# A change to a kernel

A Trainium2 kernel in raw Bass. Each change is traced through the code before it is run; then its result is given, and at the end why.

## The inputs

From the reference program:

~~~python
kernel_name = 'mk_flamingo_gated_d1_seqx_r2_7133c5'
~~~

The reference program's inputs, by name, type and shape:

~~~text
x: float32 [16, 256, 512]
ctx_1024: float32 [16, 256, 512]
g_xattn: float32 [1]
g_ffn: float32 [1]
L0_xattn_igate_kernel: float32 [1536, 8]
L0_xattn_igate_bias: float32 [8]
L0_xattn_fgate_kernel: float32 [1536, 8]
L0_xattn_fgate_bias: float32 [8]
L0_ffn_w_gate: float32 [2048, 512]
L0_ffn_w_up: float32 [2048, 512]
L0_ffn_w_down: float32 [512, 2048]
~~~

## The kernel

This version passes the check below. Parts that the changes do not touch are left out, as marked.

~~~python
from contextlib import ExitStack
import concourse.bass as bass
from concourse import mybir
F32 = mybir.dt.float32
F16 = mybir.dt.float16
BF16 = mybir.dt.bfloat16
ALU = mybir.AluOpType
ACT = mybir.ActivationFunctionType
AX_X = mybir.AxisListType.X
P = 128
MAGIC32 = 12582912.0
MAGIC16 = 1536.0
# ... lines 13 to 17 left out
STAT_K, RSTD_K, Q_K = 4, 2, 2
# ... lines 19 to 29 stand in the diff
    CH = 512
    NC = FF // CH
# ... lines 32 to 34 left out
    assert T == 2 and KD == 4 and NC == 4 and NH == 8 and KF == 16 and B % 2 == 0
    with ExitStack() as stack:
        def sb(name, shape, dt):
            return stack.enter_context(nc.sbuf_tensor(name, shape, dt))
        def psum(name, shape, dt):
            return stack.enter_context(nc.psum_tensor(name, shape, dt))
        def sem(name):
# ... lines 42 to 62 stand in the diff
        wprod = sb("wprod", [P, 3], F32)
# ... lines 64 to 67 left out
        mv = sb("mv", [P, T, 2], F32)
        lnv = sb("lnv", [P, T], F32)
        rstd = sb("rstd", [P, T], F32)
        q = sb("q", [P, T, D], F32)
        qT = [sb(f"qT{i}", [P, KD, S], F32) for i in range(2)]
        cT = [sb(f"cT{i}", [P, KD, S], F32) for i in range(2)]
# ... lines 74 to 98 left out
        x2 = [sb(f"x2_{i}", [P, T, D], F32) for i in range(2)]
# ... lines 100 to 111 left out
        xm = ysq
# ... lines 113 to 119 stand in the diff
        hmax = sb("hmax", [P, T], F32)
        hm1 = sb("hm1", [P, T], F32)
# ... lines 122 to 128 stand in the diff
        tp = psum("tp", [P, 512], F32)
# ... lines 130 to 144 stand in the diff
        gp_passed, dve_passed, pe_passed = sem("gp_passed"), sem("dve_passed"), sem("pe_passed")
        stat_step = sem("stat_step")
        rstd_step = sem("rstd_step")
# ... lines 148 to 166 left out
        g_full = sem("g_full")
        u_full = sem("u_full")
        g_free = sem("g_free")
        r2_ready = sem("r2_ready")
        h_done = sem("h_done")
# ... lines 172 to 175 left out
        def at(n, *batches):
            return isinstance(n, int) and n in batches
# ... lines 178 to 190 left out
        def token_use(n):
            return 10 if at(n, 0) else ITER * LAST + 7 if at(n, LAST) else ITER * n + 9
# ... lines 193 to 198 left out
        def alone(eng, passed):
# ... lines 200 to 207 stand in the diff
            step(None, 0, 1, 1)
# ... lines 209 to 213 left out
            step(LAST - 1, LAST, None, 0)
# ... lines 215 to 237 stand in the diff
                        sp.wait_ge(x2_ready[t], n - 1)
                sp.dma_start(xs[par][:, :, :], x[bass.ds(n, 1), :, :].rearrange("o (t p) d -> p (o t) d", p=P)).then_inc(x_in[par], 16)
                sp.dma_start(cx[par][:, :, :], ctx_in[bass.ds(n, 1), :, :].rearrange("o (t p) d -> p (o t) d", p=P)).then_inc(c_in[par], 16)
# ... lines 241 to 250 stand in the diff
                        store(b - 1, 1)
                    store(b, 0)
                if m is not None and n is not None and not at(m, LAST):
                    load(m + 1, 1 - par)
            schedule(sp, step)
            store(LAST, 1)
            for t in range(T):
                sp.wait_ge(out_done[t], 16 * B)
        @block.gpsimd
        def _(gp):
            nc.gpsimd.memset(ident[:, :], 0.0).then_inc(consts, 1)
            gp.wait_ge(consts, 1)
            nc.gpsimd.affine_select(out=ident[:, :], in_=ident[:, :], compare_op=ALU.not_equal, fill=1.0,
                                    base=0, pattern=[[-1, P]], channel_multiplier=1).then_inc(consts, 1)
            nc.gpsimd.memset(eps_ln[:, :], LN_EPS).then_inc(consts, 1)
            nc.gpsimd.memset(upper[:, :], 1.0).then_inc(consts, 1)
            nc.gpsimd.memset(ones[:, :], 1.0).then_inc(consts, 1)
            nc.gpsimd.memset(zeros8[:, :], 0.0).then_inc(consts, 1)
            for i in range(2):
# ... lines 270 to 300 stand in the diff
                        dv = dmat[:, 2 * p + e, 0:3:2, :]
                        nc.gpsimd.affine_select(out=dv, in_=dv, compare_op=ALU.is_ge, fill=0.0, base=0,
                                                pattern=[[0, 2], [1, P]], channel_multiplier=-1).then_inc(d_ready, 1)
                    if p == 1:
                        gp.wait_ge(c_in[npar], loads_of(n, npar))
                        if not at(n, 0):
                            gp.wait_ge(tp_full, head_use(n - 1, NP - 1) + 1)
# ... lines 308 to 345 stand in the diff
                if not (isinstance(k, int) and k < 2):
                    act.wait_ge(h_done, k - 1)
                nc.scalar.activation(relu[:, c % 2, :], gb[c % 2][:, :], ACT.Relu).then_inc(g_free, 1)
                act.wait_ge(g_free, k + 1)
                nc.scalar.activation(relu[:, c % 2, :], relu[:, c % 2, :], ACT.Square).then_inc(r2_ready, 1)
            def columns(m, i, dst, t):
                act.wait_ge(a_full[t], column_use(m, i) + 1)
                nc.scalar.activation(dst[:, :, t * P:(t + 1) * P],
                                     ab[t][:, :].rearrange("p (k s) -> p k s", s=P), ACT.Copy).then_inc(a_free[t], 1)
            def hidden_cols(b, t):
                act.wait_ge(a_full[0], hidden_use(b, t) + 1)
                if not (at(b, 0) and t == 0):
                    act.wait_ge(y_full, 2 * b + t)
                nc.scalar.activation(hqT[:, 0:KF // 2, :], abh[0].rearrange("p (k s) -> p k s", s=P), ACT.Copy,
                                     bias=-MAGIC16).then_inc(a_free[0], 1)
            def tokens(n, npar):
                for t in range(T):
                    act.wait_ge(a_full[t], token_use(n) + 1)
                    nc.scalar.activation(xqT[npar][:, t, :, :], abh[t][:, 0:D].rearrange("p (k s) -> p k s", s=P), ACT.Copy,
                                         bias=-MAGIC16).then_inc(a_free[t], 1)
# ... lines 366 to 368 left out
            def exponentials(n, p, npar):
                act.wait_ge(a_full[p % 2], exponent_use(n, p // 2) + 1)
                for e in range(2):
# ... lines 372 to 374 left out
                    last = nc.scalar.activation(dmat[:, hd, 2, :], eb[:, P:S], ACT.Exp, bias=a[npar][:, 1, hd:hd + 1])
                last.then_inc(a_free[p % 2], 1)
            def heads(n, p):
# ... lines 378 to 380 left out
                nc.scalar.activation(ysb[:, :, 2 * p:2 * p + 2, :],
                                     tp[:, 0:T * 2 * VW].rearrange("p (t e v) -> p t e v", t=T, e=2),
                                     ACT.Copy).then_inc(tp_free, 1)
            def rstd_of(variances, logs, out_tile, step_sem, base):
                nc.scalar.activation(logs, variances, ACT.Ln, bias=eps_ln[:, :]).then_inc(step_sem, 1)
                act.wait_ge(step_sem, base + 1)
                nc.scalar.activation(out_tile, logs, ACT.Exp, scale=-0.5).then_inc(step_sem, 1)
            def step(b, n, m, par):
                npar = 1 - par
                prev = b is not None and not at(b, 0)
# ... lines 391 to 440 stand in the diff
                if n is not None:
                    heads(n, 3)
                    act.wait_ge(tp_free, head_use(n, NP - 1) + 1)
# ... lines 444 to 456 stand in the diff
                    act.wait_ge(rms_step, 2 * n + 1)
# ... lines 458 to 472 stand in the diff
                    act.wait_ge(ln2_step, LN2_K * n + 12)
                    nc.scalar.activation(xq[:, 1, :], xm[:, 1, :], ACT.Copy, scale=qs[:, 1:2], bias=MAGIC16).then_inc(xq_ready, 1)
                if m is not None:
                    act.wait_ge(gate_step, GATE_K * m + 1)
                    nc.scalar.activation(eabs[:, :, :], nabs[:, :, :], ACT.Exp).then_inc(gate_act, 1)
                    act.wait_ge(gate_act, 2 * m + 1)
# ... lines 479 to 496 stand in the diff
        def _(dve):
            def weight_scale(m):
                base = WINV[m] - 3
                dve.wait_ge(total_done, m + 1)
                nc.vector.tensor_reduce(wmean[:, m:m + 1], yb[:, 0:4], axis=AX_X, op=ALU.add).then_inc(winv_step, 1)
                dve.wait_ge(winv_step, base + 1)
                nc.vector.tensor_scalar(wmean[:, m:m + 1], wmean[:, m:m + 1], 1.0 / (FF * D), QUANT_EPS,
                                        ALU.mult, ALU.max).then_inc(winv_step, 1)
                dve.wait_ge(winv_step, base + 2)
# ... lines 506 to 532 stand in the diff
                dve.wait_ge(u_full, k + 1)
                nc.vector.tensor_tensor(h[t][:, c * CH:(c + 1) * CH], relu[:, c % 2, :], ub[c % 2][:, :],
                                        ALU.mult).then_inc(h_done, 1)
            def hidden_max(b, t, part):
                split = (3, 2)[t]
                first, last = ((0, split), (split, NC))[part]
                dve.wait_ge(h_done, 8 * b + 4 * t + last)
                nc.vector.tensor_reduce(hmaxes[:, t, part:part + 1], h[t][:, first * CH:last * CH], axis=AX_X, op=ALU.max,
                                        apply_absolute_value=True).then_inc(quant_step, 1)
            def quantise_hidden(b, t, par):
# ... lines 543 to 547 left out
                nc.vector.tensor_scalar(hm1[:, t:t + 1], hmax[:, t:t + 1], c3[par][:, t:t + 1], QUANT_EPS,
                                        ALU.mult, ALU.max).then_inc(quant_step, 1)
# ... lines 550 to 552 left out
                nc.vector.tensor_scalar(hqs[:, t:t + 1], rhm[:, t:t + 1], c3[par][:, t:t + 1], 127.0,
# ... lines 554 to 560 stand in the diff
                    nc.vector.tensor_scalar(hq[:, half], h[t][:, half], hqs[:, t:t + 1], MAGIC16, ALU.mult, ALU.add).then_inc(quant_step, 1)
                nc.vector.tensor_scalar(dq[:, t:t + 1], hm1[:, t:t + 1], wprod[:, 2:3], None, ALU.mult).then_inc(quant_step, 1)
            def hidden_cols(b, t):
                dve.wait_ge(a_full[1], hidden_use(b, t) + 1)
                if not (at(b, 0) and t == 0):
                    dve.wait_ge(y_full, 2 * b + t)
                nc.vector.tensor_scalar(hqT[:, KF // 2:KF, :], abh[1].rearrange("p (k s) -> p k s", s=P), MAGIC16, None,
                                        ALU.subtract).then_inc(a_free[1], 1)
# ... lines 569 to 576 left out
            def attention_stats(m, par):
                dve.wait_ge(x_in[par], loads_of(m, par))
                for t in range(T):
                    nc.vector.bn_stats(st[:, t, :], xs[par][:, t, :]).then_inc(stat_step, 1)
                for t in range(T):
                    dve.wait_ge(stat_step, STAT_K * m + 1 + t)
                    alone(dve, dve_passed)
                    nc.vector.bn_aggr(mv[:, t, :], st[:, t, :]).then_inc(stat_step, 1)
            def attention_norm(m, par):
                dve.wait_ge(rstd_step, RSTD_K * (m + 1))
                dve.wait_ge(stat_step, STAT_K * (m + 1))
                for t in range(T):
                    nc.vector.tensor_scalar(q[:, t, :], xs[par][:, t, :], mv[:, t, 0:1], rstd[:, t:t + 1],
                                            ALU.subtract, ALU.mult).then_inc(q_ready, 1)
# ... lines 591 to 624 left out
            def weigh(n, hd):
                dve.wait_ge(a_full[hd % 2], score_use(n, hd // 2) + 1)
                dve.wait_ge(d_ready, NH * n + hd + 1)
                dh = dmat[:, hd, :, :].rearrange("p c s -> p (c s)")
                nc.vector.scalar_tensor_tensor(dh, ab[hd % 2][:, 0:3 * P], HD ** -0.5, dh,
                                               ALU.mult, ALU.mult).then_inc(a_free[hd % 2], 1)
# ... lines 631 to 651 left out
            def scale_heads(n):
                dve.wait_ge(rms_step, 2 * n + 2)
                nc.vector.scalar_tensor_tensor(scl[:, :, :], rz[:, :, :], tanhs[:, 0:1], rn[:, :, :],
                                               ALU.mult, ALU.mult).then_inc(post_step, 1)
                dve.wait_ge(post_step, POST_K * n + 9)
                for t in range(T):
                    nc.vector.tensor_tensor(yo[:, t, :].rearrange("p (h d) -> p h d", d=HD), ysb[:, t, :, 0:HD],
                                            scl[:, t, :, None].to_broadcast([P, NH, HD]), ALU.mult).then_inc(post_step, 1)
            def residual(n, npar):
                dve.wait_ge(post_step, POST_K * n + 10)
                if not at(n, 0, 1):
                    dve.wait_ge(o_ready, 2 * n - 2)
                nc.vector.tensor_tensor(x2[npar][:, 0, :], yo[:, 0, :], xs[npar][:, 0, :], ALU.add).then_inc(x2_ready[0], 1)
# ... lines 665 to 698 left out
            def step(b, n, m, par):
                npar = 1 - par
                prev = b is not None and not at(b, 0)
                first = n is None and m is not None
                second = b is None and n is not None
                if b is not None:
                    hidden(b, 0, 0)
                    hidden(b, 0, 1)
                    if prev:
# ... lines 708 to 780 stand in the diff
                    quantise_tokens(n, npar)
                if m is not None:
# ... lines 783 to 794 stand in the diff
                    cumulative(m, par)
                if b is not None:
                    hidden(b, 1, 3)
# ... lines 798 to 811 stand in the diff
                        output(b, 0, par)
            schedule(dve, step)
            hidden_cols(LAST, 1)
            output(LAST, 1, LAST % 2)
# ... lines 816 to 848 stand in the diff
                        last = nc.tensor.matmul(bank[c % 2][:, :], xqT[par][:, t, d, :], w[:, d, c * CH:(c + 1) * CH],
                                                start=(d == 0), stop=(d == KD - 1))
                    last.then_inc(full, 1)
            def hidden_transposes(b, t):
                use = hidden_use(b, t)
                for e in range(2):
                    pe.wait_ge(quant_step, QUANT_K * (2 * b + t) + QUANT_K - 2 + e)
                    pe.wait_ge(a_free[e], use)
                    for s in range(KF // 2):
                        piece = e * KF // 2 + s
                        last = nc.tensor.transpose(abh[e][:, s * P:(s + 1) * P], hq[:, piece * P:(piece + 1) * P], identh[:, :])
                    last.then_inc(a_full[e], 1)
            def down(b, t, first, last, between=None):
                for c in range(first, last):
                    if c == 0 and not (at(b, 0) and t == 0):
# ... lines 864 to 869 stand in the diff
                    if between is not None:
                        between(c - first)
            def scores(n, hd, npar):
                e, kd = hd % 2, hd // 2
                rows = slice(HD * e, HD * (e + 1))
                pe.wait_ge(a_free[e], score_use(n, kd))
                nc.tensor.matmul(ab[e][:, 0:S], cT[npar][rows, kd, 0:P], qT[npar][rows, kd, 0:S], start=True, stop=True)
                nc.tensor.matmul(ab[e][:, S:S + P], cT[npar][rows, kd, P:S], qT[npar][rows, kd, P:S], start=True, stop=True).then_inc(a_full[e], 1)
            def heads_out(n, p, npar):
                pe.wait_ge(values_ready, n + 1)
                pe.wait_ge(tp_free, head_use(n, p))
                for e in range(2):
# ... lines 882 to 887 left out
                    last = nc.tensor.matmul(o1, dmat[:, hd, 2, :], values[:, 1, hd, :], start=False, stop=True)
# ... lines 889 to 941 left out
            def token_columns(n):
                for t in range(T):
# ... lines 944 to 948 left out
                    for kd in range(KD):
                        last = nc.tensor.transpose(abh[t][:, kd * P:(kd + 1) * P], xq[:, t, kd * P:(kd + 1) * P], identh[:, :])
                    last.then_inc(a_full[t], 1)
            def step(b, n, m, par):
                npar = 1 - par
                prev = b is not None and not at(b, 0)
                first = n is None and m is not None
                second = b is None and n is not None
                third = at(b, 0)
                if b is not None and not third:
                    chunk(b, 0, 0, par)
                if n is not None:
                    pe.wait_ge(max_step, MAX_K * (n + 1))
                    pe.wait_ge(mid_ready, n + 1)
# ... lines 963 to 970 stand in the diff
                if b is not None:
# ... lines 972 to 980 left out
                if n is not None and not third:
                    exponents(n, 2, npar)
# ... lines 983 to 1010 stand in the diff
                    scores(n, 7, npar)
# ... lines 1012 to 1023 stand in the diff
                    hidden_transposes(b, 0)
# ... lines 1025 to 1029 left out
                if b is not None:
                    down(b, 0, 0, KF // 4)
                    down(b, 0, KF // 4, KF // 2, None if m is None else lambda i: gate_products(m, par, i, i + 1))
                elif m is not None:
                    gate_products(m, par, 0, KD)
                if m is not None:
                    q_columns(m, par)
# ... lines 1037 to 1045 stand in the diff
                if m is not None:
# ... lines 1047 to 1049 left out
                if m is not None:
# ... lines 1051 to 1073 stand in the diff
    gated_block(nc, *args, out)
    r = run_bass_kernel_spmd(nc, [arrays], core_ids=[0])
    return r.results[0]["out_0"]
~~~

## The check

Each version is built for the chip and then run in the instruction-level simulator with its race detector on. The run must end, and the outputs must be finite and agree with the reference within bounds. A version can fail by a data race, a semaphore race, a deadlock, NaN or inf, wrong values, a read of memory that it has not written, or a refusal by the build. The simulator fills memory that was never written with NaN and refuses most reads of bytes that still belong to an earlier tile.

## Change 1, to the kernel above

~~~diff
--- before.py
+++ after.py
@@ -19,11 +19,11 @@
 GATE_K, MAX_K, POST_K, LN2_K = 3, 4, 11, 16
 QUANT_K = 9
 GATES, CUMSUM, A_ROWS, MAX_COLS = 0, 1, 2, 3
-def gated_block(nc, x, ctx_in, g_xattn, g_ffn, wi, bi, wf, bf, w_gate, w_up, w_down, out):
+def gated_block(nc, x, ctx_in, small_in, w_gate, w_up, w_down, out):
     B, S, D = x.shape
-    NH = wi.shape[1]
+    NH = 8
     HD = D // NH
-    FF = w_gate.shape[0]
+    FF = w_gate.shape[1]
     T = S // P
     KD = D // P
     KF = FF // P
@@ -42,21 +42,21 @@
             return stack.enter_context(nc.semaphore(name))
         ident = sb("ident", [P, P], F32)
         identh = sb("identh", [P, P], F16)
-        identb = sb("identb", [P, P], BF16)
         upper = sb("upper", [P, P], F32)
         ones = sb("ones", [P, P], F32)
         zeros8 = sb("zeros8", [NH, S], F32)
         pick = sb("pick", [72, NH, P], BF16)
         eps_ln = sb("eps_ln", [P, 1], F32)
         eps_rms = sb("eps_rms", [P, 1], F32)
-        gk = sb("gk", [P, 3 * KD, 2 * NH], F32)
-        gbias = sb("gbias", [P, T, 2 * NH], F32)
-        tanhs = sb("tanhs", [P, 2], F32)
+        small = sb("small", [P, small_in.shape[1]], F32)
+        gk = small[:, 0:3 * KD * 2 * NH].rearrange("p (c g) -> p c g", g=2 * NH)
+        gbias = small[:, 3 * KD * 2 * NH:(3 * KD + T) * 2 * NH].rearrange("p (t g) -> p t g", t=T)
+        tanhs = small[:, (3 * KD + T) * 2 * NH:(3 * KD + T) * 2 * NH + 2]
+        minus_magic = sb("minus_magic", [P, 1], F32)
         wgT = sb("wgT", [P, KD, FF], BF16)
         wuT = sb("wuT", [P, KD, FF], BF16)
         wdT = sb("wdT", [P, KF, D], BF16)
         stage = [sb(f"stage{i}", [P, FF * D // P], F32) for i in range(2)]
-        rounded = sb("rounded", [P, 2, FF], BF16)
         asum = sb("asum", [P, 3, 4], F32)
         wmean = sb("wmean", [P, 3], F32)
         winv = sb("winv", [P, 3], F32)
@@ -113,7 +113,7 @@
         xq = sb("xq", [P, T, D], F16)
         xqT = [sb(f"xqT{i}", [P, T, KD, P], BF16) for i in range(2)]
         h = [stage[1][:, FF * t:FF * (t + 1)] for t in range(T)]
-        relu = stage[1][:, FF * 2:FF * 2 + 2 * CH].rearrange("p (i c) -> p i c", i=2)
+        relu = sb("relu", [P, 2, CH], F32)
         ot = [stage[1][:, FF * 2 + 2 * CH + D * t:FF * 2 + 2 * CH + D * (t + 1)] for t in range(T)]
         hqT = stage[1][:, FF * 3:FF * 3 + FF // 2].bitcast(BF16).rearrange("p (k s) -> p k s", s=P)
         hmaxes = sb("hmaxes", [P, T, 2], F32)
@@ -122,7 +122,7 @@
         rhm = sb("rhm", [P, T], F32)
         hqs = sb("hqs", [P, T], F32)
         dq = sb("dq", [P, T], F32)
-        hq = stage[0][:, 0:FF // 2].bitcast(F16)
+        hq = sb("hq", [P, FF], F16)
         gb = [psum(f"gb{i}", [P, CH], F32) for i in range(2)]
         ub = [psum(f"ub{i}", [P, CH], F32) for i in range(2)]
         yb = psum("yb", [P, D], F32)
@@ -130,15 +130,14 @@
         ab = [psum(f"ab{i}", [P, 512], F32) for i in range(2)]
         abh = [ab[i][:, :].bitcast(F16) for i in range(2)]
         w_in = [[sem(f"w_in{m}_{i}") for i in range(4)] for m in range(3)]
-        small_in = sem("small_in")
+        small_ready = sem("small_ready")
         consts = sem("consts")
         asum_done = [sem(f"asum_done{i}") for i in range(2)]
         total_done = sem("total_done")
         winv_step = sem("winv_step")
-        w_scaled = [sem(f"w_scaled{i}") for i in range(2)]
-        w_round = [sem(f"w_round{i}") for i in range(2)]
-        wt_full = sem("wt_full")
-        wt_free = sem("wt_free")
+        w_scaled = [sem(f"w_scaled{m}") for m in range(3)]
+        w_low = sem("w_low")
+        w_ready = [sem(f"w_ready{m}") for m in range(3)]
         tanh_done = sem("tanh_done")
         x_in = [sem(f"x_in{i}") for i in range(2)]
         c_in = [sem(f"c_in{i}") for i in range(2)]
@@ -200,8 +199,14 @@
             eng.sem_inc(passed, 1)
         PW = FF * D // P // 4
         WINV, WSUM = (3, 6, 11), (1, 4, 9)
-        def wt_bank(g):
-            return (gb + ub)[g % 4][:, :].bitcast(BF16)
+        def weight_piece(m, i):
+            return stage[m % 2][:, PW * i:PW * (i + 1)]
+        def ternary_piece(m, i):
+            if m == 2:
+                return wdT[:, KD * i:KD * (i + 1), :]
+            return (wgT, wuT)[m][:, :, CH * i:CH * (i + 1)]
+        def by_rows(piece):
+            return piece.rearrange("p (k c) -> p k c", k=KD)
         block = stack.enter_context(nc.Block())
         def schedule(eng, step):
             step(None, None, 0, 0)
@@ -215,23 +220,18 @@
             step(LAST, None, None, 1)
         @block.sync
         def _(sp):
+            sp.dma_start(small[:, :], small_in).then_inc(small_ready, 16)
             sp.dma_start(xs[0][:, :, :], x[0].rearrange("(t p) d -> p t d", p=P)).then_inc(x_in[0], 16)
             sp.dma_start(cx[0][:, :, :], ctx_in[0].rearrange("(t p) d -> p t d", p=P)).then_inc(c_in[0], 16)
-            for i, (kern, bias) in enumerate(((wi, bi), (wf, bf))):
-                sp.dma_start(gk[:, :, i * NH:(i + 1) * NH], kern.rearrange("(c p) h -> p c h", p=P)).then_inc(small_in, 16)
-                for t in range(T):
-                    sp.dma_start(gbias[:, t, i * NH:(i + 1) * NH],
-                                 bias.rearrange("(o h) -> o h", o=1).to_broadcast([P, NH])).then_inc(small_in, 16)
-            for i, g in enumerate((g_xattn, g_ffn)):
-                sp.dma_start(tanhs[:, i:i + 1], g.rearrange("(o h) -> o h", o=1).to_broadcast([P, 1])).then_inc(small_in, 16)
-            def weights(m, w):
-                wv = w.rearrange("(r p) d -> p r d", p=P)
-                sv = stage[m % 2][:, :].rearrange("p (r d) -> p r d", d=w.shape[1])
-                rows = w.shape[0] // P // 4
-                for i in range(4):
+            def weights(m, w, first, last):
+                wv = w.rearrange("(k p) f -> p k f", p=P)
+                for i in range(first, last):
                     if m == 2:
-                        sp.wait_ge(w_round[i % 2], i // 2 + 1)
-                    sp.dma_start(sv[:, rows * i:rows * (i + 1), :], wv[:, rows * i:rows * (i + 1), :]).then_inc(w_in[m][i], 16)
+                        sp.wait_ge(w_ready[0], i + 1)
+                        src = wv[:, KD * i:KD * (i + 1), :]
+                    else:
+                        src = wv[:, :, CH * i:CH * (i + 1)]
+                    sp.dma_start(by_rows(weight_piece(m, i)), src).then_inc(w_in[m][i], 16)
             def load(n, par):
                 if not (isinstance(n, int) and n < 2):
                     for t in range(T):
@@ -241,10 +241,11 @@
             def store(b, t):
                 sp.wait_ge(o_ready, 2 * b + t + 1)
                 sp.dma_start(out[bass.ds(b, 1), t * P:(t + 1) * P, :].rearrange("o p d -> p (o d)"), ot[t][:, :]).then_inc(out_done[t], 16)
-            weights(0, w_gate)
+            weights(0, w_gate, 0, 4)
+            weights(1, w_up, 0, 2)
             load(1, 1)
-            weights(1, w_up)
-            weights(2, w_down)
+            weights(1, w_up, 2, 4)
+            weights(2, w_down, 0, 4)
             def step(b, n, m, par):
                 if b is not None:
                     if not at(b, 0):
@@ -270,31 +271,27 @@
                 nc.gpsimd.memset(mparts[i][:, :], 0.0).then_inc(consts, 1)
             nc.gpsimd.memset(pick[:, :, :], 0.0).then_inc(consts, 1)
             nc.gpsimd.memset(eps_rms[:, :], RMS_EPS).then_inc(consts, 1)
+            nc.gpsimd.memset(minus_magic[:, :], -MAGIC32).then_inc(consts, 1)
             nc.gpsimd.memset(values[:, :, :, HD:VW], 1.0).then_inc(consts, 1)
-            gp.wait_ge(consts, 11)
+            gp.wait_ge(consts, 12)
             nc.gpsimd.affine_select(out=upper[:, :], in_=upper[:, :], compare_op=ALU.is_ge, fill=0.0,
                                     base=0, pattern=[[1, P]], channel_multiplier=-1).then_inc(consts, 1)
             for part in range(3):
-                gp.wait_ge(consts, 12 + part)
+                gp.wait_ge(consts, 13 + part)
                 nc.gpsimd.affine_select(out=pick[:, :, :], in_=pick[:, :, :], compare_op=ALU.not_equal, fill=1.0,
                                         base=-32 * part, pattern=[[-1, NH], [0, P]], channel_multiplier=1).then_inc(consts, 1)
             nc.gpsimd.tensor_copy(identh[:, :], ident[:, :]).then_inc(consts, 1)
-            nc.gpsimd.tensor_copy(identb[:, :], ident[:, :]).then_inc(consts, 1)
-            gp.wait_ge(small_in, 16 * 8)
+            gp.wait_ge(small_ready, 16)
             nc.gpsimd.tensor_tensor(gk[:, KD:2 * KD, :], gk[:, KD:2 * KD, :], gk[:, 2 * KD:3 * KD, :], ALU.add).then_inc(consts, 1)
             def scale_weight(m, i):
                 gp.wait_ge(winv_step, WINV[m])
-                w = stage[m % 2][:, PW * i:PW * (i + 1)]
-                nc.gpsimd.tensor_scalar(w, w, winv[:, m:m + 1], MAGIC32, ALU.mult, ALU.add).then_inc(w_scaled[0], 1)
+                w = weight_piece(m, i)
+                nc.gpsimd.tensor_scalar(w, w, winv[:, m:m + 1], MAGIC32, ALU.mult, ALU.add).then_inc(w_scaled[m], 1)
             def step(b, n, m, par):
                 if n is None:
-                    if m is not None:
-                        scale_weight(0, 0)
                     return
                 npar = 1 - par
                 for p in range(NP):
-                    if b is None and p == 2:
-                        scale_weight(0, 2)
                     gp.wait_ge(a_free[p % 2], exponent_use(n, p // 2) + 1)
                     alone(gp, gp_passed)
                     for e in range(2):
@@ -308,38 +305,40 @@
                         alone(gp, gp_passed)
                         nc.gpsimd.tensor_copy(values[:, :, :, 0:HD],
                                               cx[npar][:, :, :].rearrange("p t (h d) -> p t h d", d=HD)).then_inc(values_ready, 1)
+                    if b is None:
+                        scale_weight(0, p)
+                    if at(b, 0) and p == 1:
+                        scale_weight(2, 0)
+                        scale_weight(2, 1)
                 if b is None:
                     scale_weight(1, 0)
-                    scale_weight(1, 2)
+                    scale_weight(1, 1)
                 gp.wait_ge(post_step, POST_K * n + 11)
                 if not at(n, 0, 1):
                     gp.wait_ge(o_ready, 2 * n - 2)
                 nc.gpsimd.tensor_tensor(x2[npar][:, 1, :], yo[:, 1, :], xs[npar][:, 1, :], ALU.add).then_inc(x2_ready[1], 1)
                 if b is None:
-                    scale_weight(2, 0)
-                    scale_weight(2, 2)
+                    scale_weight(1, 2)
+                    scale_weight(1, 3)
             schedule(gp, step)
         @block.scalar
         def _(act):
-            act.wait_ge(small_in, 16 * 8)
+            act.wait_ge(small_ready, 16)
             nc.scalar.activation(tanhs[:, :], tanhs[:, :], ACT.Tanh).then_inc(tanh_done, 1)
             nc.scalar.preload_act_table_set("natural_log_exp_and_others")
-            def magnitudes(m, i):
-                before = 4 * m + i - 2
+            def magnitudes(m, i, before):
                 act.wait_ge(w_in[m][i], 16)
-                if before > 0:
+                if before:
                     act.wait_ge(asum_done[1], before)
-                nc.scalar.activation(x2[1][:, :, :].rearrange("p t d -> p (t d)").bitcast(BF16), stage[m % 2][:, PW * i:PW * (i + 1)],
-                                     ACT.Abs, accum_out=asum[:, m, i:i + 1]).then_inc(asum_done[1], 1)
+                nc.scalar.activation(wdT[:, 0:KD, :], by_rows(weight_piece(m, i)), ACT.Abs, accum_out=asum[:, m, i:i + 1]).then_inc(asum_done[1], 1)
             def scale_weight(m, i):
                 act.wait_ge(winv_step, WINV[m])
-                w = stage[m % 2][:, PW * i:PW * (i + 1)]
-                nc.scalar.activation(w, w, ACT.Copy, scale=winv[:, m:m + 1], bias=MAGIC32).then_inc(w_scaled[1], 1)
-            def round_weight(m, i):
-                k = 4 * m + i
-                act.wait_ge(w_scaled[1], 2 * m + i // 2 + 1)
-                act.wait_ge(wt_full, 2 * (k - 1))
-                nc.scalar.activation(rounded[:, 1, :], stage[m % 2][:, PW * i:PW * (i + 1)], ACT.Copy, bias=-MAGIC32).then_inc(w_round[1], 1)
+                w = weight_piece(m, i)
+                nc.scalar.activation(w, w, ACT.Copy, scale=winv[:, m:m + 1], bias=MAGIC32).then_inc(w_scaled[m], 1)
+            def sign_weight(m, i, scaled):
+                act.wait_ge(w_scaled[m], scaled)
+                nc.scalar.activation(ternary_piece(m, i), by_rows(weight_piece(m, i)), ACT.Sign,
+                                     bias=minus_magic[:, :]).then_inc(w_ready[m], 1)
             def relu_square(b, t, c):
                 k = 8 * b + 4 * t + c
                 act.wait_ge(g_full, k + 1)
@@ -391,50 +390,49 @@
                 first = n is None and m is not None
                 second = b is None and n is not None
                 third = at(b, 0)
-                if third:
-                    round_weight(2, 3)
-                elif b is not None:
+                if b is not None and not third:
                     relu_square(b, 0, 0)
                 if n is not None:
                     exponentials(n, 0, npar)
                     exponentials(n, 1, npar)
-                if second:
-                    scale_weight(0, 1)
-                if third:
+                if third or second:
                     exponentials(n, 2, npar)
                     exponentials(n, 3, npar)
+                if third:
                     relu_square(b, 0, 0)
                 if b is not None:
                     relu_square(b, 0, 1)
+                if third:
+                    magnitudes(2, 0, 4)
                 if prev:
                     hidden_cols(b - 1, 1)
                 if b is not None:
                     relu_square(b, 0, 2)
-                if n is not None and not third:
+                if third:
+                    magnitudes(2, 1, 5)
+                if n is not None and not third and not second:
                     exponentials(n, 2, npar)
                     exponentials(n, 3, npar)
                 if second:
-                    scale_weight(0, 3)
-                    for i in range(4):
-                        magnitudes(1, i)
+                    sign_weight(0, 0, 1)
+                    magnitudes(1, 0, 2)
                 if first:
                     act.wait_ge(consts, 3)
-                if m is not None:
+                if m is not None and not second:
                     act.wait_ge(stat_step, STAT_K * m + 4)
                     rstd_of(mv[:, :, 1], lnv[:, :], rstd[:, :], rstd_step, RSTD_K * m)
                 if n is not None:
                     exp_minus_max(n, npar)
                     heads(n, 0)
-                if second:
-                    for i in range(4):
-                        magnitudes(2, i)
                 if b is not None:
                     relu_square(b, 0, 3)
+                if third:
+                    magnitudes(2, 2, 6)
+                    magnitudes(2, 3, 7)
                 if n is not None:
                     heads(n, 1)
                     if second:
-                        scale_weight(1, 1)
-                        round_weight(1, 1)
+                        sign_weight(0, 1, 2)
                     heads(n, 2)
                 if b is not None:
                     relu_square(b, 1, 0)
@@ -444,13 +442,21 @@
                     for t in range(T):
                         nc.scalar.activation(ysq[:, t, :].rearrange("p (h d) -> p h d", d=HD), ysb[:, t, :, 0:HD],
                                              ACT.Square).then_inc(sq_ready, 1)
+                if third:
+                    scale_weight(2, 2)
+                    scale_weight(2, 3)
+                    sign_weight(2, 0, 4)
+                    sign_weight(2, 1, 4)
                 if b is not None:
                     relu_square(b, 1, 1)
                     hidden_cols(b, 0)
+                if third:
+                    sign_weight(2, 2, 4)
+                    sign_weight(2, 3, 4)
                 if second:
-                    for t in range(T):
-                        columns(m, 0, cT[par], t)
-                    scale_weight(1, 3)
+                    magnitudes(1, 2, 3)
+                    act.wait_ge(stat_step, STAT_K * m + 4)
+                    rstd_of(mv[:, :, 1], lnv[:, :], rstd[:, :], rstd_step, RSTD_K * m)
                 if n is not None:
                     act.wait_ge(post_step, POST_K * n + 8)
                     nc.scalar.activation(lz[:, :, :], zz2[:, :, :], ACT.Ln, bias=eps_rms[:, :]).then_inc(rms_step, 1)
@@ -458,15 +464,13 @@
                     nc.scalar.activation(rz[:, :, :], lz[:, :, :], ACT.Exp, scale=-0.5).then_inc(rms_step, 1)
                 if b is not None:
                     relu_square(b, 1, 2)
-                if m is not None and not second:
+                if second:
+                    sign_weight(0, 2, 3)
+                if m is not None:
                     for t in range(T):
                         columns(m, 0, cT[par], t)
-                if m is not None:
                     for t in range(T):
                         columns(m, 1, qT[par], t)
-                if second:
-                    round_weight(1, 3)
-                    scale_weight(2, 1)
                 if n is not None:
                     act.wait_ge(ln2_step, LN2_K * n + 4)
                     rstd_of(mv2[:, :, 1], lnv2[:, :], rstd2[:, :], ln2_act, 2 * n)
@@ -479,18 +483,17 @@
                     nc.scalar.activation(lpe[:, :, :], eabs[:, :, :], ACT.Ln, bias=1.0).then_inc(gate_act, 1)
                 if b is not None:
                     relu_square(b, 1, 3)
+                if first:
+                    magnitudes(0, 2, 0)
                 if second:
-                    scale_weight(2, 3)
-                if first:
-                    magnitudes(0, 2)
-                    magnitudes(0, 3)
+                    sign_weight(0, 3, 4)
                 if n is not None:
                     tokens(n, npar)
-                if second:
-                    round_weight(2, 1)
                 if m is not None:
                     act.wait_ge(max_step, MAX_K * m + 2)
                     nc.scalar.activation(mparts[par][32:32 + NH, :], mres[:, :], ACT.Copy).then_inc(mid_ready, 1)
+                if first:
+                    magnitudes(0, 3, 1)
             schedule(act, step)
             hidden_cols(LAST, 1)
         @block.vector
@@ -506,27 +509,14 @@
                 nc.vector.reciprocal(winv[:, m:m + 1], wmean[:, m:m + 1]).then_inc(winv_step, 1)
             def magnitudes(m, i):
                 dve.wait_ge(w_in[m][i], 16)
-                nc.vector.tensor_reduce(asum[:, m, i:i + 1], stage[m % 2][:, PW * i:PW * (i + 1)], axis=AX_X, op=ALU.add,
+                nc.vector.tensor_reduce(asum[:, m, i:i + 1], weight_piece(m, i), axis=AX_X, op=ALU.add,
                                         apply_absolute_value=True).then_inc(asum_done[0], 1)
-            def round_weight(m, i):
-                k = 4 * m + i
-                dve.wait_ge(w_scaled[i % 2], 2 * m + i // 2 + 1)
-                if k >= 2:
-                    dve.wait_ge(wt_full, 2 * (k - 1))
-                nc.vector.tensor_scalar(rounded[:, i % 2, :], stage[m % 2][:, PW * i:PW * (i + 1)], MAGIC32, None,
-                                        ALU.subtract).then_inc(w_round[i % 2], 1)
-            def weight_cols(m, i):
-                for e in range(2):
-                    g = 8 * m + 2 * i + e
-                    dve.wait_ge(wt_full, g + 1)
-                    if m < 2:
-                        r0 = 4 * i + 2 * e
-                        dst = (wgT if m == 0 else wuT)[:, :, r0 * P:(r0 + 2) * P].rearrange("p k (r s) -> p r k s", s=P)
-                        src = wt_bank(g).rearrange("p (r k s) -> p r k s", r=2, k=KD)
-                    else:
-                        dst = wdT[:, 8 * e:8 * e + 8, i * P:(i + 1) * P]
-                        src = wt_bank(g).rearrange("p (k s) -> p k s", s=P)
-                    nc.vector.tensor_scalar(dst, src, -1.0, 1.0, ALU.max, ALU.min).then_inc(wt_free, 1)
+            def round_weight(i):
+                dve.wait_ge(w_scaled[1], i + 1)
+                nc.vector.tensor_scalar(ternary_piece(1, i), by_rows(weight_piece(1, i)), MAGIC32, -1.0,
+                                        ALU.subtract, ALU.max).then_inc(w_low, 1)
+                dve.wait_ge(w_low, i + 1)
+                nc.vector.tensor_scalar(ternary_piece(1, i), ternary_piece(1, i), 1.0, None, ALU.min).then_inc(w_ready[1], 1)
             def hidden(b, t, c):
                 k = 8 * b + 4 * t + c
                 dve.wait_ge(r2_ready, k + 1)
@@ -554,7 +544,6 @@
                                         ALU.mult, ALU.mult).then_inc(quant_step, 1)
                 dve.wait_ge(quant_step, k + 4)
                 if at(b, 0) and t == 0:
-                    dve.wait_ge(w_round[0], 5)
                     dve.wait_ge(winv_step, WINV[2] + 1)
                 for e in range(2):
                     half = slice(e * FF // 2, (e + 1) * FF // 2)
@@ -708,73 +697,64 @@
                         hidden_cols(b - 1, 1)
                 if n is not None:
                     negated_max(n)
-                if m is not None:
+                if m is not None and not second:
                     attention_stats(m, par)
                 if b is not None:
                     hidden(b, 0, 2)
-                if second:
-                    round_weight(0, 0)
-                    round_weight(0, 1)
-                    weight_cols(0, 0)
                 if n is not None:
                     weigh(n, 0)
                     weigh(n, 1)
-                if second:
-                    round_weight(0, 2)
-                    weight_cols(0, 1)
-                    round_weight(0, 3)
                 if prev:
                     output(b - 1, 1, npar)
                 if n is not None:
                     weigh(n, 2)
                     weigh(n, 3)
                     if second:
-                        weight_cols(0, 2)
-                if m is not None:
+                        magnitudes(1, 1)
+                if m is not None and not second:
                     attention_norm(m, par)
                 if b is not None:
                     hidden_max(b, 0, 0)
                 if n is not None:
                     weigh(n, 4)
                     weigh(n, 5)
+                if first:
+                    magnitudes(0, 0)
+                if b is not None:
+                    hidden(b, 0, 3)
+                if n is not None:
+                    weigh(n, 6)
+                    weigh(n, 7)
+                    if at(b, 0):
+                        weight_scale(2)
+                        dve.wait_ge(winv_step, WINV[2])
+                        dve.wait_ge(tanh_done, 1)
+                        nc.vector.scalar_tensor_tensor(wprod[:, 2:3], wmean[:, 2:3], 1.0 / 127.0, tanhs[:, 1:2],
+                                                       ALU.mult, ALU.mult).then_inc(winv_step, 1)
+                if b is not None:
+                    quantise_hidden(b, 0, par)
+                    hidden(b, 1, 0)
+                if n is not None:
+                    normaliser(n, npar)
                 if second:
-                    weight_cols(0, 3)
+                    attention_stats(m, par)
+                    magnitudes(1, 3)
+                    attention_norm(m, par)
+                if b is not None:
+                    hidden_cols(b, 0)
+                    hidden(b, 1, 1)
+                if n is not None:
+                    if at(n, 0):
+                        dve.wait_ge(tanh_done, 1)
+                    scale_heads(n)
+                    residual(n, npar)
+                if second:
                     weight_scale(1)
                     dve.wait_ge(winv_step, WINV[1])
                     nc.vector.tensor_tensor(wprod[:, 0:1], wmean[:, 0:1], wmean[:, 0:1], ALU.mult).then_inc(winv_step, 1)
                     dve.wait_ge(winv_step, WINV[1] + 1)
                     nc.vector.tensor_tensor(wprod[:, 1:2], wprod[:, 0:1], wmean[:, 1:2], ALU.mult).then_inc(winv_step, 1)
                     dve.wait_ge(winv_step, WINV[1] + 2)
-                if first:
-                    magnitudes(0, 0)
-                    magnitudes(0, 1)
-                if b is not None:
-                    hidden(b, 0, 3)
-                if n is not None:
-                    weigh(n, 6)
-                    weigh(n, 7)
-                if second:
-                    round_weight(1, 0)
-                    weight_cols(1, 0)
-                    round_weight(1, 2)
-                if b is not None:
-                    quantise_hidden(b, 0, par)
-                    hidden(b, 1, 0)
-                if n is not None:
-                    normaliser(n, npar)
-                if second:
-                    weight_cols(1, 1)
-                    weight_scale(2)
-                    dve.wait_ge(winv_step, WINV[2])
-                    dve.wait_ge(tanh_done, 1)
-                    nc.vector.scalar_tensor_tensor(wprod[:, 2:3], wmean[:, 2:3], 1.0 / 127.0, tanhs[:, 1:2],
-                                                   ALU.mult, ALU.mult).then_inc(winv_step, 1)
-                if b is not None:
-                    hidden_cols(b, 0)
-                    hidden(b, 1, 1)
-                if n is not None:
-                    scale_heads(n)
-                    residual(n, npar)
                 if b is not None:
                     hidden(b, 1, 2)
                 if n is not None:
@@ -783,12 +763,12 @@
                     gates_in(m)
                 if b is not None and m is not None:
                     output(b, 0, par)
+                if second:
+                    round_weight(0)
                 if m is not None:
-                    if second:
-                        weight_cols(1, 2)
                     log_forget(m)
                 if second:
-                    round_weight(2, 0)
+                    round_weight(1)
                 if b is not None:
                     hidden_max(b, 1, 0)
                 if m is not None:
@@ -798,14 +778,11 @@
                 if m is not None:
                     running_max(m, par)
                 if first:
+                    magnitudes(0, 1)
                     weight_scale(0)
                 if second:
-                    weight_cols(1, 3)
-                    weight_cols(2, 0)
-                    round_weight(2, 2)
-                    weight_cols(2, 1)
-                    weight_cols(2, 2)
-                    weight_cols(2, 3)
+                    round_weight(2)
+                    round_weight(3)
                 if b is not None:
                     quantise_hidden(b, 1, par)
                     if m is None:
@@ -816,33 +793,20 @@
         @block.tensor
         def _(pe):
             def weight_total(m):
-                pe.wait_ge(asum_done[0], 2)
-                pe.wait_ge(asum_done[1], 4 * m + 2)
+                pe.wait_ge(asum_done[0], (2, 4, 4)[m])
+                pe.wait_ge(asum_done[1], (2, 4, 8)[m])
                 if m == 0:
                     pe.wait_ge(consts, 18)
                 else:
                     pe.wait_ge(winv_step, WSUM[m - 1])
                 nc.tensor.matmul(yb[:, 0:4], ones[:, :], asum[:, m, :], start=True, stop=True).then_inc(total_done, 1)
-            def weight_columns(m, i, between=None):
-                pe.wait_ge(w_round[i % 2], 2 * m + i // 2 + 1)
-                for e in range(2):
-                    g = 8 * m + 2 * i + e
-                    if g >= 4:
-                        pe.wait_ge(wt_free, g - 3)
-                    for s in range(8):
-                        piece = e * 8 + s
-                        last = nc.tensor.transpose(wt_bank(g)[:, s * P:(s + 1) * P], rounded[:, i % 2, piece * P:(piece + 1) * P], identb[:, :])
-                        if s == 7:
-                            last.then_inc(wt_full, 1)
-                        if between is not None:
-                            between(piece)
             def chunk(b, t, c, par, first=0, last=2):
                 k = 8 * b + 4 * t + c
                 if c == 0:
                     pe.wait_ge(a_free[t], token_use(b) + 1)
+                for bank, w, full, free, ready in ((gb, wgT, g_full, g_free, w_ready[0]), (ub, wuT, u_full, h_done, w_ready[1]))[first:last]:
                     if at(b, 0) and t == 0:
-                        pe.wait_ge(wt_free, 24)
-                for bank, w, full, free in ((gb, wgT, g_full, g_free), (ub, wuT, u_full, h_done))[first:last]:
+                        pe.wait_ge(ready, c + 1)
                     if not (isinstance(k, int) and k < 2):
                         pe.wait_ge(free, k - 1)
                     for d in range(KD):
@@ -864,6 +828,8 @@
                         pe.wait_ge(o_ready, 2 * b + t)
                     if c % (KF // 2) == 0:
                         pe.wait_ge(a_free[c // (KF // 2)], hidden_use(b, t) + 1)
+                    if at(b, 0) and t == 0 and c % KD == 0:
+                        pe.wait_ge(w_ready[2], c // KD + 1)
                     done = nc.tensor.matmul(yb[:, :], hqT[:, c, :], wdT[:, c, :], start=(c == 0), stop=(c == KF - 1))
                     if c == KF - 1:
                         done.then_inc(y_full, 1)
@@ -963,8 +929,6 @@
                     exponents(n, 0, npar)
                     exponents(n, 1, npar)
                 if third:
-                    weight_columns(2, 2)
-                    weight_columns(2, 3)
                     exponents(n, 2, npar)
                     exponents(n, 3, npar)
                     chunk(b, 0, 0, par)
@@ -983,28 +947,19 @@
                     exponents(n, 3, npar)
                 if b is not None:
                     chunk(b, 0, 3, par)
-                if second:
-                    weight_columns(0, 0)
                 if prev:
                     down(b - 1, 1, 0, KF // 2)
                 if n is not None:
                     scores(n, 0, npar)
                     scores(n, 1, npar)
-                if second:
-                    weight_columns(0, 1)
                 if prev:
                     down(b - 1, 1, KF // 2, KF)
                 if n is not None:
                     scores(n, 2, npar)
                     scores(n, 3, npar)
-                    if second:
-                        weight_columns(0, 2)
                     heads_out(n, 0, npar)
                     scores(n, 4, npar)
                     scores(n, 5, npar)
-                if second:
-                    weight_columns(0, 3)
-                    weight_total(1)
                 if n is not None:
                     heads_out(n, 1, npar)
                     scores(n, 6, npar)
@@ -1012,12 +967,11 @@
                     heads_out(n, 2, npar)
                 if b is not None:
                     chunk(b, 1, 0, par)
-                if second:
-                    weight_columns(1, 0)
                 if n is not None:
                     heads_out(n, 3, npar)
                 if second:
-                    weight_columns(1, 1)
+                    weight_total(1)
+                if third:
                     weight_total(2)
                 if b is not None:
                     chunk(b, 1, 1, par)
@@ -1037,9 +991,7 @@
                 if b is not None:
                     down(b, 0, KF // 2, KF // 2 + 1)
                     down(b, 0, KF // 2 + 1, KF, None if m is None else lambda i: gate_products(m, par, KD + 2 * i, KD + 2 * i + 2))
-                elif second:
-                    weight_columns(1, 2, lambda i: gate_products(m, par, KD + i, KD + i + 1))
-                elif first:
+                elif m is not None:
                     gate_products(m, par, KD, T * 2 * KD)
                 if b is not None and m is not None:
                     chunk(b, 1, 3, par)
@@ -1051,23 +1003,27 @@
                     a_rows(m, par)
                 if first:
                     weight_total(0)
-                if second:
-                    weight_columns(1, 3)
-                    weight_columns(2, 0)
-                    weight_columns(2, 1)
             schedule(pe, step)
             hidden_transposes(LAST, 1)
             down(LAST, 1, 0, KF)
-_INS = ["x", "ctx_1024", "g_xattn", "g_ffn", "L0_xattn_igate_kernel", "L0_xattn_igate_bias",
-        "L0_xattn_fgate_kernel", "L0_xattn_fgate_bias", "L0_ffn_w_gate", "L0_ffn_w_up", "L0_ffn_w_down"]
+_INS = ["x", "ctx_1024", "small", "w_gate", "w_up", "w_down"]
 def kernel(**inputs):
     import numpy as np
     import concourse.bacc as bacc
     from concourse.bass_utils import run_bass_kernel_spmd
     nc = bacc.Bacc("TRN2", target_bir_lowering=False, num_devices=1)
+    laid = {name: np.asarray(a) for name, a in inputs.items()}
+    heads = laid["L0_xattn_igate_bias"].shape[0]
+    kernels = np.concatenate([laid["L0_xattn_igate_kernel"], laid["L0_xattn_fgate_kernel"]], axis=1)
+    kernels = kernels.reshape(-1, P, 2 * heads).transpose(1, 0, 2).reshape(P, -1)
+    biases = np.concatenate([laid["L0_xattn_igate_bias"], laid["L0_xattn_fgate_bias"]] * 2
+                            + [laid["g_xattn"], laid["g_ffn"]]).reshape(1, -1)
+    laid["small"] = np.concatenate([kernels, np.broadcast_to(biases, (P, biases.shape[1]))], axis=1)
+    for name in ("w_gate", "w_up", "w_down"):
+        laid[name] = laid["L0_ffn_" + name].T
     arrays, args = {}, []
     for name in _INS:
-        a = np.ascontiguousarray(inputs[name])
+        a = np.ascontiguousarray(laid[name])
         arrays[f"in_{name}"] = a
         args.append(nc.dram_tensor(f"in_{name}", a.shape, mybir.dt.from_np(a.dtype), kind="ExternalInput").ap())
     out = nc.dram_tensor("out_0", inputs["x"].shape, F32, kind="ExternalOutput").ap()
~~~

### Trace

1. Hunks in the diff's order.
 - Signature and sizes: `small_in` becomes a DRAM operand, `NH = 8`, FF comes from `w_gate.shape[1]`.
 - Buffers: `identb` and `rounded` go. `small` carries `gk`, `gbias` and `tanhs` as views. `minus_magic` is new. `relu` and `hq` leave `stage` for their own tensors.
 - Semaphores: `small_ready`, per-matrix `w_scaled`, `w_low` and `w_ready` replace `w_round`, `wt_full` and `wt_free`.
 - Helpers: `weight_piece`, `ternary_piece`, `by_rows`.
 - sync: one small load, pre-transposed weight loads, reordered around `load(1, 1)`.
 - gpsimd: const counts shift; `scale_weight` moves into the head loop.
 - scalar: `magnitudes` into `wdT`, new `sign_weight`, reordered step.
 - vector: new `round_weight`, `weight_scale(2)` moved to the third step.
 - tensor: weight transposes removed, `weight_total` counts and places changed, `chunk` and `down` wait on `w_ready`.
 - host: `small` is packed and the weights are transposed.

2. Shapes and packing. `assert` gives KD=4, NC=4, KF=16, so D=512 and FF=2048. `small` holds 12·16 + 2·16 + 2 = 226 columns. The host makes 192 kernel columns in (p, c, g) order, then igate and fgate biases twice, then the two gains. The views match. `weight_piece` is 2048 columns; `by_rows` gives [128, 4, 512], equal to `wv[:, :, CH*i:CH*(i+1)]` and to `wv[:, KD*i:KD*(i+1), :]`. The operands agree.

3. Space: `relu` adds 4096 bytes and `hq` adds 4096. `rounded` frees 2·2048·2 = 8192 and `identb` frees 256. `small` is 904 bytes against 768+128+8. No growth.

4. consts. ident takes 2, then eps_ln, upper, ones and zeros8 give 6, mparts 8, pick 9, eps_rms 10, minus_magic 11, values 12. The wait for 12 fits; upper makes 13, pick 14 to 16 behind waits 13 to 15, identh 17, gk 18. PE's `pe.wait_ge(consts, 18)` still means everything.

5. Scratch writes of ACT `magnitudes` into `wdT[:, 0:KD, :]`. Could two overlap, or overlap the ternary weights? The calls are (0,2,0), (0,3,1), (1,0,2), (1,2,3), (2,0,4) to (2,3,7). Each waits for the count of earlier calls in `asum_done[1]`. `sign_weight(2, 0, 4)` needs scaled pieces, which need total 2, which needs `asum_done[1]` at 8. Ordered.

6. Sums. DVE does (0,0), (0,1), (1,1), (1,3), so `asum_done[0]` ends at 4; ACT ends at 8. The tuples (2, 4, 4) and (2, 4, 8) fit.

7. `winv_step`. `weight_scale(0)` gives 1 to 3. `weight_scale(1)` gives 4 to 6, and its two products give 7 and 8. `weight_scale(2)` gives 9 to 11 and its product 12. WINV = (3, 6, 11) fits. Before `weight_scale(2)` the semaphore cannot exceed 8.

8. Aliases in `stage[1]`. Could `h` overwrite unread w_up pieces? `round_weight(3)` ends the reads with `dve.wait_ge(w_low, i + 1)` at 4, in the second step and on the engine that writes `h`. `hqT` follows through quant_step. Closed. For `stage[0]`, `sp.wait_ge(w_ready[0], i + 1)` holds each w_down load until `sign_weight(0, i)` has read the piece.

9. Second step, Pool. With b=None and n=0, `scale_weight(0, p)` runs for p = 0 to 3 and waits for `winv_step` 3. That comes from the first step: DVE's `magnitudes(0, 0)` and `magnitudes(0, 1)`, ACT's two, PE's `weight_total(0)`, then `weight_scale(0)`. None needs a Pool head of step two, so Pool proceeds. `scale_weight(1, i)` comes after the head loop and needs 6; `weight_scale(1)` on DVE comes after `residual`, behind all `weigh` calls, so the loop has ended by then. Between the two pairs Pool waits for `post_step` from `scale_heads`, which DVE issues before `weight_scale(1)`. `scale_weight(1, 0)` stands before Pool's `x2_ready[1]` increment, but DVE meets `weight_scale(1)` straight after `residual`, so nothing there waits on Pool. It runs.

10. Third step, Pool, b=0, n=1. Does the moved scaling wait on something that needs later Pool work? The new lines are inside `for p in range(NP)`: `if at(b, 0) and p == 1:` then `scale_weight(2, 0)`, `scale_weight(2, 1)`. The first instruction there is `gp.wait_ge(winv_step, WINV[2])`, that is 11. Pool has then issued heads p=0 and p=1 only. Each p runs two `affine_select`s with `.then_inc(d_ready, 1)`. With 8 from n=0, `d_ready` stands at 8 + 4 = 12.

11. What makes 11? Only `weight_scale(2)` on DVE. It is now called after
 `weigh(n, 6)` and `weigh(n, 7)`, under `if at(b, 0):`. The old call in the second step is removed with the old hunk, so no earlier source remains.

12. DVE up to that call: `weigh(1, 0)` to `weigh(1, 3)` wait for `d_ready` 9 to 12 and can pass. `weigh(1, 4)` runs `dve.wait_ge(d_ready, NH * n + hd + 1)` = 8 + 4 + 1 = 13. The thirteenth increment belongs to Pool's p=2, which is behind Pool's wait for `winv_step` 11. DVE stands at 13 with `winv_step` at 8, and Pool stands at 11. The two waits close a cycle.

13. Could another increment break it? The printed `d_ready` increments are Pool's, two for each of four p, which matches NH per batch. `winv_step` increments are DVE's alone and in program order. PE's `weight_total(2)` is also behind `heads_out(n, 3)`, which uses weighed `dmat`, so moving only the sum would not reach Pool either. Per the Trainium skill's architecture page, each engine has its own instruction stream and they meet only through semaphores, so no other path wakes either queue. Lines 209 to 213 hide the exact third call, but the step with b=0 is what `third` and `at(b, 0)` name, and it carries n=1.

14. Remaining places: `w_scaled[2]` is waited for only at its full 4, so two incrementing engines cause no ambiguity; `chunk`'s and `down`'s `w_ready` waits of 1 to 4 follow ACT or DVE in order. `yb` in `down` is behind quantise_hidden's wait for 12.

15. Weighing: data paths, counts and aliases close. The Pool wait at p=1 in the third step is met on every schedule, since both halves are fixed program order. The forecast is a hang there, before any output of batch 0 is stored.

Verdict before the run: it deadlocks (chance of passing: 3 in 100).

### Result

The version deadlocked.

~~~text
DeadlockException: Deadlock detected!
simulate(): machine quiescent with 25 timeline(s) still parked — deadlock:
  Core 0: DVE waits for PL, PL waits for DVE.
  The program has branches, so an instruction said to be still to come may never run.
  Core 0: DVE is stuck at I-1519 (TensorScalarPtr, kernel.py:618): d_ready (Sem148) is 12 and must be >= 13. PL I-263 (TensorScalarAffineSelect, kernel.py:299) would add 1, but comes 3 instructions after I-258, where PL is stuck; 35 more instructions would add to it.
  Core 0: PL is stuck at I-258 (TensorScalarPtr, kernel.py:289): winv_step
~~~

## Trying a fix

Steps 10 to 12 found this. DVE's I-1519 is the `d_ready` wait for 13 in `weigh`; PL's I-258 is `scale_weight(2, 0)` at p=1, waiting on `winv_step`, whose value is cut off. The scaling must follow Pool's last head but precede its `post_step` wait.

~~~diff
--- before.py
+++ after.py
@@ -308,7 +308,7 @@
                     if b is None:
                         scale_weight(0, p)
-                    if at(b, 0) and p == 1:
-                        scale_weight(2, 0)
-                        scale_weight(2, 1)
+                if at(b, 0):
+                    scale_weight(2, 0)
+                    scale_weight(2, 1)
                 if b is None:
                     scale_weight(1, 0)
~~~

Pool now issues all eight `d_ready` increments of batch 1 before it waits for `winv_step` 11, so DVE reaches `weight_scale(2)` and PE reaches `weight_total(2)`. Placing the calls before the `post_step` wait matters, because ACT's `sign_weight(2, 0, 4)` precedes `relu_square(b, 1, 1)`, which DVE needs before `scale_heads`. Counts and space stay unchanged. The remaining risk is a race or value fault in later code that the hang hid. Chance of passing: 84 in 100.

The patched version passed the check.

The pass confirms that the third step's waits can be met once the calls follow the head loop, and the check finds no later fault in the patched version, which was not run on a chip. The patch cures the cycle with a change of order alone. No possible overlap is lost: `weight_scale(2)` follows `weigh(n, 7)`, so the scaling could not run beside heads 4 to 7. No other printed place needs mending.

## Why change 1 failed

Two in-order queues must not each wait for an increment that stands behind the other's wait. Before the change, Pool called `scale_weight(2, 0)` at the end of the second step, after its head loop, so every `affine_select` that DVE needed on the way to `weight_scale(2)` was already issued. The Trainium skill's hang-debugging page lists an unsatisfiable set of semaphore waits as a cause of hangs, so a chip would hang too (not run).

The trace in hindsight. Steps 10 to 12 decided it. The message prints the 13, the 12 and that Pool is stuck on `winv_step`; the 11 and the 8 (3 + 3 + 2) are counted from the code and not shown by the run.

Step 9 is false in "so the loop has ended by then": the eighth `d_ready` increment comes before `scale_weight(0, 3)` on Pool, so the `weigh` calls prove only that the selects are done. Its conclusion stands, since `scale_weight(0, 3)` needs only 3.

Step 13 inferred the third call, which stands in left-out lines; the blocked `d_ready` value of 13 agrees with `n = 1`.

To carry over. When a wait or its producer is moved, check whether the producer first needs, directly or through other engines, an increment that now stands behind the wait on its own queue, such as one from a later trip of the same loop.
